# A change to a kernel

A Trainium2 kernel in raw Bass. Each change is traced through the code before it is run; then its result is given, and at the end why.

## The inputs

From the reference program:

~~~python
kernel_name = 'mk_adaln_ffn_d2_seqx_r4_058f0b'
~~~

The reference program's inputs, by name, type and shape:

~~~text
x: float32 [32, 64, 1024]
itok_B_0_7: int32 [32]
itok_B_78_3631: int32 [32]
L0_cond_W: float32 [1024, 1024]
L0_cond_Wr: float32 [8, 1024]
L0_cond_A: float32 [8, 16, 1024]
L0_cond_B: float32 [8, 1024, 16]
L0_ffn_Wq: float32 [64, 1024]
L0_ffn_Wr: float32 [48, 64]
L0_ffn_aux_keys: float32 [256, 64]
L0_ffn_aux_values: float32 [256, 1024]
L0_ffn_Wvd: float32 [64, 1024]
L0_ffn_Wvu: float32 [1024, 64]
L0_ffn_Wu1: float32 [256, 1024]
L0_ffn_bu1: float32 [256]
L0_ffn_Wu2: float32 [1, 256]
L0_ffn_bu2: float32 [1]
L0_ffn_gate_w1: float32 []
L0_ffn_gate_bias: float32 []
L0_ffn_log_rel: float32 [256]
L1_cond_log_dt: float32 [64]
L1_cond_C: float32 [64, 64, 2]
L1_cond_log_A_real: float32 [64, 64]
L1_cond_A_imag: float32 [64, 64]
L1_cond_D: float32 [64]
L1_ffn_c1_w: float32 [16, 1024]
L1_ffn_c2_w: float32 [3584, 16]
L1_ffn_w1: float32 [3584, 1024]
L1_ffn_w2t: float32 [3584, 1024]
~~~

## The kernel

This version passes the check below. Parts that the changes do not touch are left out, as marked.

~~~python
from contextlib import ExitStack
import numpy as np
import concourse.bass as bass
from concourse import mybir
F32 = mybir.dt.float32
F16 = mybir.dt.float16
I32 = mybir.dt.int32
ALU = mybir.AluOpType
ACT = mybir.ActivationFunctionType
AX_X = mybir.AxisListType.X
P = 128
B, H, L = 32, 64, 1024
TOK = B * H
KT = L // P
GT = 512
NG = TOK // GT
TPG = GT // P
BPT = P // H
HPG = H // NG
NE, RK = 8, 16
BOT, RD, NS = 64, 48, 256
UH = 256
SN = 64
TA, TB = 32, 32
RANK, INTER, BLK = 16, 3584, 64
IT = INTER // P
CI = 4
NC = IT // CI
RING = 6
BODY = 3
PAIR = 2 * P
STEP = 2
NT = TOK // P
SPC = NT // STEP
ST = STEP * P
OP = KT // 2
KROWS = L + P
RB = 32
C1R = 80
S_W = 64.0
# ... lines 41 to 68 left out
        self.region, self.words, self.at = region, words, 0
    def take(self, shape, dt=F32, parts=P):
        n = int(np.prod(shape))
        words = n if dt != F16 else (n + 1) // 2
        words = (words + 7) // 8 * 8
        ap = self.region[0:parts, self.at:self.at + words]
        if dt != F32:
            ap = ap.bitcast(dt)
        ap = ap[:, 0:n]
        self.at += words
        assert self.at <= self.words, (self.at, self.words)
        if len(shape) == 2:
            ap = ap.rearrange("p (a b) -> p a b", a=shape[0])
        elif len(shape) == 3:
            ap = ap.rearrange("p (a b c) -> p a b c", a=shape[0], b=shape[1])
        return ap
def build(nc, xT, WT, WrT, AT, BT, WqT, Wr, Wr2T, keysT, valuesT, WvdT, WvuT, Wu1T, packed, Dh, c1P, c2T, w1L, w2, ids,
          lens, out):
    with ExitStack() as ctx:
# ... lines 88 to 92 left out
        AR = ctx.enter_context(nc.sbuf_tensor("AR", [P, WORDS], F32))
        PS = ctx.enter_context(nc.psum_tensor("PS", [P, 8, 512], F32))
        PSH = PS[:, :, :].bitcast(F16)
        kp = [nc.dram_tensor(n, (H, KROWS), F16).ap() for n in ("taps_hi", "taps_lo")]
# ... lines 97 to 102 left out
        fsp = [xr.take([KT, TOK], F16) for _ in range(2)]
# ... lines 104 to 109 left out
        eT = stage[1].rearrange("p (n t) -> p n t", n=2)
        z_at = a.at - 2 * L
        z_all = AR[:, z_at:z_at + TOK]
# ... lines 113 to 122 left out
        ones = sq[:, 0:P]
# ... lines 124 to 126 left out
        kf = hg32[0:TA, :].rearrange("p (h b) -> p h b", h=HPG)
        hgsp = [a.take([GT], F16) for _ in range(2)]
        ksp = [a.take([HPG, TB], F16, TA) for _ in range(2)]
        qT = a.take([GT])
        MK = a.take([2 * NS])
        AV = a.take([2, 2 * BOT])
# ... lines 133 to 143 left out
        gate = a.take([12, NT])
# ... lines 145 to 148 left out
        Dall = a.take([H], F32, TA)
        c = Arena(AR, WORDS)
        c.at = u1_at
        wvu32 = c.take([L])
# ... lines 153 to 163 left out
        w2_at = f.at
        w2r = [f.take([RING, L], F16) for _ in range(2)]
        m_at = f.at
        msp = [f.take([2, CI, ST], F16) for _ in range(2)]
        a1s = f.take([TOK], F16, C1R)
        c2s = f.take([INTER], F16, C1R)
        mk_at = f.at
        mtok = [f.take([2, CI * P], F16) for _ in range(2)]
        mk = f.take([2, CI * P], F16)
        fst = [f.take([512]) for _ in range(2)]
        m32 = f.take([CI * P])
        bm = f.take([BLK // 8])
        idF = f.take([P], F16)
        nk_i = f.take([NT], I32)
# ... lines 178 to 189 stand in the diff
        ymask = f2.take([KT, 2 * B])
        s_x = sem("x_loaded")
# ... lines 192 to 196 left out
        s_fold = sem("folded_operands_loaded")
        s_xh = sem("x_hi_made")
        s_xl = sem("x_lo_made")
        s_pre = sem("prep_product")
        s_prev = sem("prep_evacuated")
# ... lines 202 to 219 left out
        s_u = sem("uncertainty_hidden_ready")
# ... lines 221 to 226 left out
        s_str = sem("token_sums_read")
# ... lines 228 to 232 left out
        s_k = sem("taps_ready")
        s_kc = sem("taps_split")
        s_kst = sem("taps_stored")
# ... lines 236 to 239 left out
        s_wvu = sem("Wvu_loaded")
        s_var = sem("variance_ready")
        s_lv = sem("log_variance_ready")
        s_lvs = sem("log_variance_sums_ready")
# ... lines 244 to 246 left out
        s_ulp = sem("x1_lo_made_by_gpsimd")
# ... lines 248 to 251 left out
        s_gsum = sem("log_var_summed")
# ... lines 253 to 262 left out
        s_zc = sem("memory_reading_copied")
# ... lines 264 to 266 left out
        s_ul = sem("x1_lo_made")
# ... lines 268 to 270 left out
        s_cv = sem("head_convolved")
# ... lines 272 to 277 left out
        s_a1 = sem("rank_product_ready")
        s_a1h = sem("rank_hi_made")
        s_a1l = sem("rank_lo_made")
# ... lines 281 to 291 left out
        START = 4
# ... lines 293 to 299 left out
        pieces += [
            (Bsp[0], Bsp[1], BT, [L], S_W),
            (Qsp[0][:, :, 0:BOT], Qsp[1][:, :, 0:BOT], WqT.rearrange("(k p) e -> p k e", p=P), [KT, BOT], 1.0),
# ... lines 303 to 306 left out
        NPC = len(pieces)
        N_A = 2
# ... lines 309 to 314 stand in the diff
            s = stage[n % 4][:, 0:int(np.prod(shape))]
            return s.rearrange("p (a b) -> p a b", a=shape[0]) if len(shape) == 2 else s
        def head_of(x, h, n):
            v = x.rearrange("p k (b h) -> p k h b", h=H)
            return v[:, :, bass.ds(h, n), :] if n > 1 else v[:, :, bass.ds(h, 1), :].rearrange("p k c b -> p k (c b)")
# ... lines 320 to 322 left out
        small_loads = [(cst, packed), (Dall[TA - 1:TA, :], Dh)]
# ... lines 324 to 329 left out
        NSM = len(small_loads)
# ... lines 331 to 345 left out
        def chunk_pieces(s, phase, last=False):
# ... lines 347 to 372 left out
        KST_FIRST, KST_GROUP = 32, 32 * HPG
        def tap_rows(i, g, hh):
            src = kp[i][bass.ds(g * HPG + hh, 1), 0:L]
# ... lines 376 to 378 left out
        def _(sp):
            xv = xT.rearrange("(k p) t -> p k t", p=P)
            ov = out.rearrange("(k p) t -> p k t", p=P)
            for n, (hi, lo, src, shape, _) in enumerate(pieces):
                if n == N_A:
                    for k in range(0, KT, 2):
                        sp.dma_start(OUT[:, k:k + 2, 0:GT], xv[:, k:k + 2, 0:GT]).then_inc(s_xp[k // 2], 16)
                if n >= 4:
# ... lines 387 to 392 stand in the diff
            sp.wait_ge(s_pre, 3)
            sp.wait_ge(s_prev, PREV)
            with sp.Fori(0, NG - 1) as g:
                sp.wait_ge(s_xh, XP + g)
                sp.dma_start(OUT[:, :, tok(g + 1)], xv[:, :, tok(g + 1)]).then_inc(s_x, 16)
                sp.wait_ge(s_kc, START + 2 * g + 2)
# ... lines 399 to 411 stand in the diff
            sp.dma_start(id32, packed[:, C_ID:C_ID + P], allow_slow_non_contiguous=True).then_inc(s_lenl, 16)
            sp.wait_ge(s_kst, 32 + 32 * HPG * NG)
            def toeplitz(h, i):
                for j in range(2):
                    src = kp[j][bass.ds(h, 1), 0:L]
                    src = bass.AP(tensor=src.tensor, offset=src.offset, ap=[[1, P], [1, L]])
                    sp.dma_start(toep[i][j], src).then_inc(s_tp[i], 16)
            def piece(n, par, dst, src, first=False):
                if not first:
                    sp.wait_ge(s_fhi, n - 1)
                    sp.wait_ge(s_flo, n - 1)
                sp.dma_start(dst, src).then_inc(s_fst[par], 16)
# ... lines 424 to 428 left out
            def heads(q, pieces_of):
                for i in range(8):
                    if i in (0, 4):
                        pieces_of(q, i // 4)
                    sp.wait_ge(s_cv, 8 * q + i + 1)
                    toeplitz(8 * q + 4 + i, i % 4)
            def w1_piece(q, par):
                src = w1L[0:1, 0:P, 0:512]
                at = (q // 2) * (P * KT * PAIR) + (2 * (q % 2) + par) * 512
                src = bass.AP(tensor=src.tensor, offset=src.offset + at, ap=[[KT * PAIR, P], [1, 512]])
# ... lines 439 to 469 left out
        def _(pe):
            def mm3(dst, lhs, rhs, k, n, more=False):
                (lh, ll), (rh, rl) = lhs, rhs
                pe.matmul(dst, lh, rh, start=(k == 0), stop=False)
                pe.matmul(dst, lh, rl, start=False, stop=False)
                return pe.matmul(dst, ll, rh, start=False, stop=(k == n - 1 and not more))
            def fold():
                pe.wait_ge(s_fold, 16 * (NSF - NSM))
                pe.matmul(PS[0:RD, 4, 0:NS], fold_wr2, fold_keys, start=True, stop=True).then_inc(s_pre, 1)
                for n in range(2):
                    for k in range(KT):
                        mm = pe.matmul(PS[:, 4, NS + BOT * n:NS + BOT * n + BOT], vT[:, k, n * P:n * P + P], vdT[k],
                                       start=(k == 0), stop=(k == KT - 1))
                mm.then_inc(s_pre, 1)
            def fold_router():
                pe.wait_ge(s_prev, 4)
                pe.matmul(PS[0:BOT, 4, 0:NS], fold_wr, fold_rk, start=True, stop=True).then_inc(s_pre, 1)
                pe.wait_ge(s_prev, PREV)
            def read_memory(g, part):
                if part < 2:
# ... lines 490 to 492 left out
                    for t in range(2 * part, 2 * part + 2):
                        for n in range(2):
                            at = ((t % 2) * 2 + n) * P
                            mm = pe.transpose(PS[:, 6, at:at + P], e_g[:, t, n * P:n * P + P], ident)
                    mm.then_inc(s_eT, 1)
# ... lines 498 to 504 stand in the diff
                    if is_first and k % 2 == 0:
                        pe.wait_ge(s_xh, k // 2 + 1)
                        pe.wait_ge(s_xl, k // 2 + 1)
                def base(o, ks=range(KT)):
                    for k in ks:
                        mm3(PS[:, h_bank(o, is_first), :], [w[:, k, o * P:o * P + P] for w in Wsp],
                            [x[:, k, :] for x in xsp], k, KT, more=True)
                def lora(o):
                    dst = PS[:, h_bank(o, is_first), :]
# ... lines 514 to 516 left out
                    pe.matmul(dst, bl, gh, start=False, stop=True).then_inc(s_base, 1)
                def logits():
                    for t in range(TPG):
                        for k in range(KT):
                            mm = mm3(PS[:, 0, NE * t:NE * t + NE], [x[:, k, t * P:t * P + P] for x in xsp],
                                     [w[:, k, :] for w in Rsp], k, KT)
                    mm.then_inc(s_lg, 1)
                def down(ks=range(KT)):
                    for k in ks:
                        mm = mm3(PS[:, 1, :], [w[:, k, :] for w in Asp], [x[:, k, :] for x in xsp], k, KT)
                    if k == KT - 1:
                        mm.then_inc(s_ha, 1)
                def turn_gates():
                    pe.wait_ge(s_gx, g + 1)
                    for t in range(TPG):
                        mm = pe.transpose(PS[:, 4, t * P:t * P + P], Gx[:, t * P:t * P + P], ident)
                    mm.then_inc(s_gT, 1)
                if is_first:
                    pe.wait_ge(s_shi, N_A)
                    pe.wait_ge(s_slo, N_A)
# ... lines 537 to 539 left out
                    logits()
                    for k in range(KT):
                        pe.wait_ge(s_shi, N_A + k + 1)
# ... lines 543 to 549 stand in the diff
                    pe.wait_ge(s_slo, NPC)
                    turn_gates()
# ... lines 552 to 559 left out
                else:
# ... lines 561 to 565 left out
                    for o in range(KT):
                        pe.wait_ge(s_hev, START + KT * g + o - 1)
                        base(o)
                        if o == 0:
                            turn_gates()
                            continue
                        if o == 1:
                            pe.wait_ge(s_hgh, g + 1)
                            pe.wait_ge(s_hgl, g + 1)
                            lora(0)
# ... lines 576 to 591 stand in the diff
                    mm.then_inc(s_u, 1)
                pe.wait_ge(s_qT, g + 1)
                def scores(t):
                    pe.wait_ge(s_scr, START + TPG * g + t - 1)
                    pe.matmul(PS[:, 1 + 3 * (t % 2), :], qT[0:BOT, t * P:t * P + P], MK[0:BOT, :],
# ... lines 597 to 600 left out
                for h in range(HPG):
                    mm = pe.matmul(PS[0:TA, 5, h * TB:h * TB + TB], ph[1][:, h, :], ph[0][:, h, :], start=True, stop=True)
                mm.then_inc(s_k, 1)
                pe.wait_ge(s_sq, START + 2 * KT * g + 2 * KT)
                pe.wait_ge(s_gl, START + 2 * g + 2)
                for t in range(TPG):
# ... lines 607 to 610 left out
                    mm = pe.matmul(PS[:, 6, 8 + t:9 + t], gl[:, 1, c], wu2s[:, 1:2], start=False, stop=True)
                mm.then_inc(s_st, 1)
                scores(2)
                scores(3)
            group(0, is_first=True)
# ... lines 616 to 627 stand in the diff
            pe.wait_ge(s_wh, 1)
            pe.wait_ge(s_wl, 1)
            with pe.Fori(0, NG) as g:
                pe.wait_ge(s_zh, g + 1)
                pe.wait_ge(s_zl, g + 1)
                for o in range(KT):
                    pe.wait_ge(s_x1, START + KT * g + o - 3)
                    z = zsp[:, bass.ds(g, 1), :].rearrange("p a t -> p (a t)")
                    pe.matmul(PS[:, 4 + o % 4, :], wvu[0][:, o * P:o * P + P], z, start=True, stop=False)
# ... lines 637 to 644 stand in the diff
                    if i % 2 == 0:
                        pe.wait_ge(s_y, START + 4 * q + pair - 3)
                    pe.wait_ge(s_tp[i % 4], 32 * (2 * q + i // 4 + 1))
                    bank = PS[:, pair, :].rearrange("p (i c b) -> p i c b", i=KT, c=2)
                    for d in range(KT):
                        dst = bank[:, d:KT, i % 2, :]
                        th, tl = [t[:, (KT - 1 - d) * P:(KT - d) * P] for t in toep[i % 4]]
                        uh, ul = [head_of(u[:, 0:KT - d, :], q * 8 + i, 1) for u in fsp]
                        pe.matmul(dst, th, uh, start=(d == 0), stop=False)
                        pe.matmul(dst, th, ul, start=False, stop=False)
                        mm = pe.matmul(dst, tl, uh, start=False, stop=(d == KT - 1))
                    mm.then_inc(s_cv, 1)
            pe.wait_ge(s_fhi, N_C1)
# ... lines 658 to 670 stand in the diff
                if not first(n):
                    pe.wait_ge(s_mk, STEP * n + t - 1)
                T = STEP * j + t
                pe.matmul(PS[:, t, :], a1s[:, T * P:T * P + P], c2s[:, bass.ds(s * CI * P, CI * P)],
                          start=True, stop=True).then_inc(s_in, 1)
            def hidden(n, phase, j, t):
# ... lines 677 to 679 left out
                dst = PS[:, 2 + t, :]
# ... lines 681 to 694 left out
                pe.matmul(dst, yl, wh, start=False, stop=True).then_inc(s_g1, 1)
            def turn(n, t):
# ... lines 697 to 700 left out
                for part in range(2):
                    for i in range(CI):
                        at = (part * CI + i) * P
                        mm = pe.transpose(PSH[:, 4 + t, at:at + P], mtok[t][:, part, i * P:i * P + P], idF)
                mm.then_inc(s_mT, 1)
            pe.wait_ge(s_fhi, N_C2)
# ... lines 707 to 718 stand in the diff
                    wrap = (j + 1) // SPC
                    nj, nphase = (j + 1) % SPC, (phase + wrap) % BODY
                    more = not (last and wrap)
# ... lines 722 to 725 left out
                    for o in range(KT):
# ... lines 727 to 731 left out
                        dst = PS[:, 6 + o // 2 % 2, (o % 2) * ST:(o % 2) * ST + ST]
                        for k in range(CI):
                            r = (CI * phase + k) % RING
                            mm = mm3(dst, [w[:, r, o * P:o * P + P] for w in w2r], [msp[j % 2][:, part, k, :] for part in range(2)],
                                     k, CI)
                        if o % 2:
                            mm.then_inc(s_o, 1)
# ... lines 739 to 745 left out
            with pe.Fori(0, NC - BODY, BODY) as s:
                for j in range(BODY):
                    chunk(s + j, j)
            chunk(NC - 1, (NC - 1) % BODY, last=True)
        @block.scalar
        def _(act):
# ... lines 752 to 759 stand in the diff
                act.activation(hi, staged(n, shape), ACT.Copy, scale=scale).then_inc(s_shi, 1)
            def folded():
                act.wait_ge(s_pre, 2)
                act.activation(fold_rk, PS[0:RD, 4, 0:NS], ACT.Copy).then_inc(s_prev, 1)
                act.activation(MK[0:BOT, NS:2 * NS], fold_keys, ACT.Copy, scale=BOT ** -0.5).then_inc(s_prev, 1)
                for i in range(2):
                    act.activation(AV[:, :, BOT * i:BOT * i + BOT], PS[:, 4, NS:NS + 2 * BOT].rearrange("p (n c) -> p n c", n=2),
                                   ACT.Copy).then_inc(s_prev, 1)
            hi_piece(0)
            hi_piece(1)
            for n in range(N_A, NPC):
                if n == N_A:
                    for k in range(0, KT, 2):
# ... lines 773 to 792 stand in the diff
                act.wait_ge(s_gT, g + 1)
                act.activation(gTs, PS[:, 4, :], ACT.Copy).then_inc(s_gTs, 1)
                act.wait_ge(s_hg, g + 1)
                act.activation(hgsp[0], hg32, ACT.Copy).then_inc(s_hgh, 1)
                for o in range(KT):
# ... lines 798 to 800 left out
                    act.activation(h32[:, o % 2, :], PS[:, h_bank(o, is_first), :], ACT.Copy, scale=1.0 / S_W).then_inc(s_hev, 1)
                    act.wait_ge(s_hev, START + KT * g + o + 1)
                    act.activation(hsp[0][:, o, :], h32[:, o % 2, :], ACT.Copy).then_inc(s_hh, 1)
                    if not is_first and o in (2, 3):
# ... lines 805 to 811 stand in the diff
                        for i in range(2):
                            act.activation(mg[i], mg[i], ACT.Exp).then_inc(s_phd, 1)
                if not last:
                    act.wait_ge(s_x, 16 * g + 16)
                    act.activation(xsp[0], OUT[:, :, tok(g + 1)], ACT.Copy).then_inc(s_xh, 1)
                act.wait_ge(s_q, g + 1)
                act.activation(qT[0:BOT + 1, :], PS[0:BOT + 1, 5, :], ACT.Copy).then_inc(s_qT, 1)
                for n in range(2):
                    act.wait_ge(s_u, 2 * g + n + 1)
                    act.activation(gl[:, n, :], PS[:, 6 + n, :], ACT.Gelu_apprx_tanh, bias=bu1s[:, n:n + 1]).then_inc(s_gl, 1)
                for t in range(TPG):
                    act.wait_ge(s_t, TPG * g + t + 1)
                    at = bass.ds(TPG * g + t, 1)
                    act.activation(e_g[:, t, :], tm, ACT.Exp, bias=nm[:, t % 2:t % 2 + 1],
                                   accum_out=seall[:, at]).then_inc(s_e, 1)
                    if t == 1 and last:
                        act.wait_ge(s_var, 1)
                        act.activation(gate[:, 2, :], gate[:, 1, :], ACT.Ln, bias=1.0).then_inc(s_lv, 1)
                        act.activation(gate[:, 4, :], st[:, 2, :], ACT.Sigmoid, bias=scal[:, 0:1]).then_inc(s_lv, 1)
# ... lines 831 to 837 left out
            act.wait_ge(s_wvu, 32)
            act.activation(wvu[0], wvu32, ACT.Copy, scale=S_W).then_inc(s_wh, 1)
            act.wait_ge(s_un, 1)
            act.activation(gate[:, 7, :], gate[:, 6, :], ACT.Sigmoid, bias=scal[:, 2:3], scale=scal[:, 1:2]).then_inc(s_sg, 1)
            def high_memory(g):
# ... lines 843 to 854 stand in the diff
            def piece(n, par, dst, src, scale):
                act.wait_ge(s_fst[par], 8 * (n - par) + 16)
                act.activation(dst, src, ACT.Copy, scale=scale).then_inc(s_fhi, 1)
            for n in range(N_C1):
                piece(n, n, c1s[0][:, 4 * n:4 * n + 4, :], fst[n][:, 0:4 * C1R].rearrange("p (k c) -> p k c", k=4), S_W)
# ... lines 860 to 864 left out
            def convolved(q, pieces_of):
                for pair in range(4):
                    act.wait_ge(s_y, START + 4 * q + pair + 1)
                    act.activation(head_of(fsp[0], q * 8 + pair * 2, 2), y32[:, pair % 2, :].rearrange("p (k c b) -> p k c b", k=KT, c=2),
                                   ACT.Copy).then_inc(s_yh, 1)
                    if pair % 2:
                        pieces_of(q, pair // 2)
            with act.Fori(0, 4) as q:
                convolved(q, w1_piece)
            with act.Fori(4, 8) as q:
                convolved(q, c2_piece)
# ... lines 876 to 884 stand in the diff
                    act.wait_ge(s_mT, STEP * n + t - 1)
                act.activation(mtok[t][:, 0, :], m32, ACT.Copy, scale=1.0 / S_W).then_inc(s_mh, 1)
            def turned(n, t, buf):
                act.wait_ge(s_mT, STEP * n + t + 1)
                if not first(n):
# ... lines 890 to 903 stand in the diff
                what = chunk_pieces(s, phase, last)
                def pieces_of(js):
                    for j in js:
                        if j >= len(what):
                            continue
# ... lines 909 to 916 left out
                        ring, _, at = what[j]
# ... lines 918 to 936 left out
        def _(dve):
            done = [0]
            def step(ins):
                ins.then_inc(s_dve, 1)
                done[0] += 1
                dve.wait_ge(s_dve, done[0])
            dve.memset(zpad, 0.0).then_inc(s_pz, 1)
            dve.memset(Dall, 0.0).then_inc(s_pz, 1)
            def lo_piece(n):
                hi, lo, _, shape, scale = pieces[n]
# ... lines 947 to 956 left out
            dve.memset(Qsp[0][:, :, BOT:BOT + 1], 1.0).then_inc(s_dve, 1)
            dve.memset(Qsp[1][:, :, BOT:BOT + 1], 0.0).then_inc(s_one, 1)
            done[0] = 1
            dve.wait_ge(s_small, 16 * NSM)
# ... lines 961 to 966 left out
            for n in range(N_A + KT, NPC):
# ... lines 968 to 970 left out
            def wide(ap, n):
                return ap.unsqueeze(2).broadcast_to([P, TPG, n])
# ... lines 973 to 978 stand in the diff
                   .then_inc(s_str, 1)
            def variances():
                dve.wait_ge(s_str, START + NG)
                dve.wait_ge(s_sq, START + 2 * KT * NG)
                dve.wait_ge(s_kst, KST_FIRST)
                step(dve.memset(ones, 1.0))
                step(dve.tensor_scalar(gate[:, 0, :], st[:, 0, :], 1.0 / L, None, ALU.mult))
                step(dve.tensor_tensor(gate[:, 1, :], gate[:, 0, :], gate[:, 0, :], ALU.mult))
                dve.scalar_tensor_tensor(out=gate[:, 1, :], in0=st[:, 1, :], scalar=1.0 / L, in1=gate[:, 1, :], op0=ALU.mult,
                                         op1=ALU.subtract).then_inc(s_var, 1)
            def group(g, last=False):
# ... lines 990 to 1020 left out
                dve.tensor_tensor(hgsp[1], hg32, hgsp[0], ALU.subtract).then_inc(s_hgl, 1)
                for o in range(KT):
                    dve.wait_ge(s_hh, KT * g + o + 1)
                    dve.tensor_tensor(hsp[1][:, o, :], h32[:, o % 2, :], hsp[0][:, o, :], ALU.subtract).then_inc(s_hl, 1)
                    dve.tensor_tensor(OUT[:, o, tok(g)], OUT[:, o, tok(g)], h32[:, o % 2, :], ALU.add).then_inc(s_oadd, 1)
                if not last:
                    dve.wait_ge(s_xh, XP + g + 1)
                    dve.tensor_tensor(xsp[1], OUT[:, :, tok(g + 1)], xsp[0], ALU.subtract).then_inc(s_xl, 1)
                for t in range(TPG):
                    dve.wait_ge(s_sc, TPG * g + t + 1)
                    dve.tensor_tensor(SA.rearrange("p (a n) -> p a n", a=2), PS[:, 1 + 3 * (t % 2), :].rearrange("p (a n) -> p a n", a=2),
                                      lrel.unsqueeze(1).broadcast_to([P, 2, NS]), ALU.add).then_inc(s_scr, 1)
# ... lines 1033 to 1037 left out
                    step(dve.scalar_tensor_tensor(out=tm, in0=tm, scalar=-BIG, in1=SA[:, NS:2 * NS], op0=ALU.mult, op1=ALU.add))
                    dve.tensor_reduce(nm[:, t % 2:t % 2 + 1], tm, AX_X, ALU.max, negate=True).then_inc(s_t, 1)
                    if t == 1:
                        token_sums(g)
                        if last:
                            variances()
# ... lines 1044 to 1061 stand in the diff
            step(dve.tensor_scalar(gate[:, 5, :], gate[:, 5, :], 0.0, 5.0, ALU.max, ALU.min))
            step(dve.tensor_scalar(gate[:, 6, :], gate[:, 5, :], -0.5, 1.0 / 1.5, ALU.add, ALU.mult))
            dve.tensor_scalar(gate[:, 6, :], gate[:, 6, :], 0.0, 1.0, ALU.max, ALU.min).then_inc(s_un, 1)
            dve.wait_ge(s_sg, 1)
            step(dve.tensor_scalar(gate[:, 8, :], gate[:, 7, :], 0.05, None, ALU.is_ge))
            step(dve.tensor_tensor(gate[:, 8, :], gate[:, 8, :], gate[:, 7, :], ALU.mult))
            dve.wait_ge(s_e, START + NG * TPG)
            step(dve.reciprocal(gate[:, 9, :], seall))
            step(dve.tensor_tensor(gate[:, 10, :], gate[:, 8, :], gate[:, 9, :], ALU.mult))
            for g in range(NG):
# ... lines 1072 to 1081 stand in the diff
                dve.tensor_tensor(z, z, PS[:, g, :], ALU.mult).then_inc(s_zg, 1)
# ... lines 1083 to 1095 stand in the diff
            dve.wait_ge(s_lenf, 1)
            dve.wait_ge(s_aux, KT * NG)
            for k in range(KT):
                for c in range(2):
                    ins = dve.tensor_scalar(ymask[:, k, c * B:c * B + B], len_f, posF[:, k:k + 1], 1.0 / S_W, ALU.is_gt, ALU.mult)
# ... lines 1101 to 1107 left out
            def piece(n, lo, src, hi, scale):
                dve.wait_ge(s_fhi, n + 1)
                dve.scalar_tensor_tensor(out=lo, in0=src, scalar=scale, in1=hi, op0=ALU.mult, op1=ALU.subtract).then_inc(s_flo, 1)
# ... lines 1111 to 1141 left out
            with dve.Fori(0, 4) as q:
                convolved(q, w1_piece)
            with dve.Fori(4, 8) as q:
                convolved(q, c2_piece)
            def first_w2(j):
# ... lines 1147 to 1156 stand in the diff
                dve.wait_ge(s_in, STEP * n + t + 1)
                if not first(n) or t:
# ... lines 1159 to 1171 left out
                                         op1=ALU.mult).then_inc(s_m, 1)
            def low(n, t):
# ... lines 1174 to 1190 stand in the diff
                    for j in js:
                        if j < len(what):
                            ring, _, at = what[j]
                            hi, lo = [ring_slot(part, ring, at) for part in range(2)]
                            piece(N_W2 + PPC * s + j, lo, fst[j % 2], hi, S_W)
                for j in range(SPC):
# ... lines 1197 to 1199 left out
                    def add(a):
                        dve.wait_ge(s_o, START + OP * n + a + 1)
                        c = OUT[:, 2 * a:2 * a + 2, j * ST:j * ST + ST]
                        dve.scalar_tensor_tensor(out=c, in0=PS[:, 6 + a % 2, :].rearrange("p (o t) -> p o t", o=2),
                                                 scalar=1.0 / S_W, in1=c, op0=ALU.mult, op1=ALU.add).then_inc(s_oa, 1)
# ... lines 1205 to 1226 left out
        def _(pool):
            done = [0]
            def step(ins):
                ins.then_inc(s_pool, 1)
                done[0] += 1
                pool.wait_ge(s_pool, done[0])
# ... lines 1233 to 1298 left out
            def group(g):
# ... lines 1300 to 1331 left out
                pool.tensor_tensor(EA, EA, EB, ALU.add).then_inc(s_L, 1)
                pool.wait_ge(s_k, g + 1)
# ... lines 1334 to 1340 stand in the diff
def kernel(**inputs):
    import concourse.bacc as _bacc
    from concourse.bass_utils import run_bass_kernel_spmd as _run
    v = {k: np.asarray(a) for k, a in inputs.items()}
    def turned(w):
        return w.reshape(-1, KT, P)[:, :, ::-1].reshape(-1, L)
# ... lines 1347 to 1393 left out
~~~

## The check

Each version is built for the chip and then run in the instruction-level simulator with its race detector on. The run must end, and the outputs must be finite and agree with the reference within bounds. A version can fail by a data race, a semaphore race, a deadlock, NaN or inf, wrong values, a read of memory that it has not written, or a refusal by the build. The simulator fills memory that was never written with NaN and refuses most reads of bytes that still belong to an earlier tile.

## Change 1, to the kernel above

~~~diff
--- before.py
+++ after.py
@@ -178,12 +178,14 @@
         f2 = Arena(AR, WORDS)
         f2.at = w2_at
         toep = [[f2.take([L], F16) for _ in range(2)] for _ in range(4)]
-        c1s = [f2.take([KT, C1R], F16) for _ in range(2)]
         id32 = f2.take([P])
         len_i = f2.take([B], I32)
         len_f = f2.take([B])
         posF = f2.take([KT])
         nkf = f2.take([2, NT])
+        f2.at = w2_at + (RING + RING - 2) * L // 2
+        c1s = [f2.take([KT, C1R], F16) for _ in range(2)]
+        assert f2.at <= m_at
         f2.at = m_at
         y32 = f2.take([2, KT * 2 * B])
         f2.at = mk_at
@@ -309,6 +311,8 @@
         XP = KT // 2
         BANK0 = [2, 3, 5, 6, 7, 2, 3, 2]
         WIDE = 5
+        DVE_LO = (0, 3, 6)
+        assert KT - 1 not in DVE_LO
         def h_bank(o, is_first):
             return BANK0[o] if is_first else 2 + o % 2
         def staged(n, shape):
@@ -387,6 +391,9 @@
                     sp.wait_ge(s_shi, n - 3)
                     sp.wait_ge(s_slo, n - 3)
                 sp.dma_start(staged(n, shape), src).then_inc(s_stage[n % 4], 16)
+                if n == N_A + 3:
+                    for dst, fold_src in small_loads[NSM:]:
+                        sp.dma_start(dst, fold_src, allow_slow_non_contiguous=True).then_inc(s_fold, 16)
             sp.wait_ge(s_pz, 2)
             for i in range(2):
                 sp.dma_start(kp[i][:, L:KROWS], zpad[0:H, :]).then_inc(s_kst, 16)
@@ -399,13 +406,13 @@
                 for i in range(2):
                     for hh in range(HPG):
                         sp.dma_start(tap_rows(i, g, hh), ksp[i][:, hh, :]).then_inc(s_kst, 16)
+            sp.wait_ge(s_u, 2 * NG)
+            for i in range(2):
+                sp.dma_start(wvu32[BOT * i:BOT * i + BOT, :], WvuT).then_inc(s_wvu, 16)
             sp.wait_ge(s_kc, START + 2 * NG)
             for i in range(2):
                 for hh in range(HPG):
                     sp.dma_start(tap_rows(i, NG - 1, hh), ksp[i][:, hh, :]).then_inc(s_kst, 16)
-            sp.wait_ge(s_u, 2 * NG)
-            for i in range(2):
-                sp.dma_start(wvu32[BOT * i:BOT * i + BOT, :], WvuT).then_inc(s_wvu, 16)
             sp.wait_ge(s_aux, KT * NG)
             sp.dma_start(len_i, lens.partition_broadcast(P)).then_inc(s_lenl, 16)
             sp.dma_start(posF, packed[:, C_POS:C_POS + KT], allow_slow_non_contiguous=True).then_inc(s_lenl, 16)
@@ -498,7 +505,7 @@
                     return
                 pe.wait_ge(s_eTs, 2 * g + 2)
                 for n in range(2):
-                    mm = pe.matmul(PS[:, 5, :], AV[:, n, :], eT[:, n, :], start=(n == 0), stop=(n == 1))
+                    mm = pe.matmul(PS[:, 7, :], AV[:, n, :], eT[:, n, :], start=(n == 0), stop=(n == 1))
                 mm.then_inc(s_z, 1)
             def group(g, is_first=False):
                 def x_split(k):
@@ -543,7 +550,7 @@
                         pe.wait_ge(s_slo, N_A + k + 1)
                         for o in range(WIDE):
                             base(o, [k])
-                        if k == 2:
+                        if k == 5:
                             fold()
                     fold_router()
                     pe.wait_ge(s_shi, NPC)
@@ -576,16 +583,17 @@
                         lora(o)
                         if o == 2:
                             pe.wait_ge(s_str, START + g)
-                            pe.wait_ge(s_kc, START + 2 * g)
                         if 2 <= o < 5:
                             read_memory(g - 1, o - 2)
                 pe.wait_ge(s_one, 1)
-                pe.wait_ge(s_zc, g)
+                pe.wait_ge(s_kc, START + 2 * g)
                 for k in range(KT):
                     pe.wait_ge(s_hh, KT * g + k + 1)
                     pe.wait_ge(s_hl, KT * g + k + 1)
                     mm = mm3(PS[0:BOT + 1, 5, :], [w[:, k, :] for w in Qsp], [x[:, k, :] for x in hsp], k, KT)
                 mm.then_inc(s_q, 1)
+                if not is_first:
+                    pe.wait_ge(s_zc, g)
                 for n in range(2):
                     for k in range(KT):
                         mm = mm3(PS[:, 6 + n, :], [w[:, k, n * P:n * P + P] for w in U1], [x[:, k, :] for x in hsp], k, KT)
@@ -616,12 +624,11 @@
             with pe.Fori(1, NG - 1) as g:
                 group(g)
             group(NG - 1)
-            pe.wait_ge(s_str, START + NG)
-            pe.wait_ge(s_kc, START + 2 * NG)
+            pe.wait_ge(s_lvs, 1)
+            pe.matmul(PS[:, 3, 0:1], ones, gate[:, 3, 0:1], start=True, stop=True).then_inc(s_gsum, 1)
             for part in range(3):
                 read_memory(NG - 1, part)
-            pe.wait_ge(s_lvs, 1)
-            pe.matmul(PS[:, 7, 0:1], ones, gate[:, 3, 0:1], start=True, stop=True).then_inc(s_gsum, 1)
+            pe.wait_ge(s_kc, START + 2 * NG)
             for g in range(NG):
                 pe.wait_ge(s_dg, g + 1)
                 pe.matmul(PS[:, g, :], ones, diag[g].rearrange("p t c -> p (t c)"), start=True, stop=True).then_inc(s_gb, 1)
@@ -637,8 +644,8 @@
                     pe.matmul(PS[:, 4 + o % 4, :], wvu[1][0:BOT, o * P:o * P + P], z[0:BOT, :], start=False, stop=True)\
                       .then_inc(s_aux, 1)
             pe.wait_ge(s_uh, KT * NG)
-            pe.wait_ge(s_ul, KT * NG // 4)
-            pe.wait_ge(s_ulp, 3 * KT * NG // 4)
+            pe.wait_ge(s_ul, len(DVE_LO) * NG)
+            pe.wait_ge(s_ulp, (KT - len(DVE_LO)) * NG)
             with pe.Fori(0, H // 8) as q:
                 for i in range(8):
                     pair = i // 2
@@ -658,13 +665,13 @@
             pe.wait_ge(s_flo, N_C1)
             pe.wait_ge(s_yh, START + H // 2)
             pe.wait_ge(s_yl, START + H // 2)
-            with pe.Fori(0, NG // 2) as g2:
-                for j in range(2):
-                    pe.wait_ge(s_a1l, START + 2 * g2)
-                    for k in range(KT):
-                        mm = mm3(PS[0:C1R, 4 + j, :], [w[:, k, :] for w in c1s],
-                                 [y[:, k, bass.ds(g2 * 2 * GT + j * GT, GT)] for y in fsp], k, KT)
-                    mm.then_inc(s_a1, 1)
+            def rank_product(g):
+                pe.wait_ge(s_a1l, START + g - 1)
+                for k in range(KT):
+                    mm = mm3(PS[0:C1R, 6 + g % 2, :], [w[:, k, :] for w in c1s], [y[:, k, g * GT:g * GT + GT] for y in fsp], k, KT)
+                mm.then_inc(s_a1, 1)
+            rank_product(0)
+            rank_product(1)
             pe.wait_ge(s_nk, 1)
             tiles = [pe.value_load(nk_i[0:1, t:t + 1], min_val=2, max_val=KT) for t in range(NT)]
             def inter(n, s, j, t):
@@ -707,12 +714,15 @@
             pe.wait_ge(s_flo, N_C2)
             for t in range(STEP):
                 hidden(0, 0, 0, t)
-            pe.wait_ge(s_a1h, NG)
-            pe.wait_ge(s_a1l, START + NG)
+            pe.wait_ge(s_a1h, 1)
+            pe.wait_ge(s_a1l, START + 1)
             for t in range(STEP):
                 inter(0, 0, 0, t)
             for t in range(STEP):
+                rank_product(2 + t)
                 turn(0, t)
+            pe.wait_ge(s_a1h, NG)
+            pe.wait_ge(s_a1l, START + NG)
             def chunk(s, phase, last=False):
                 for j in range(SPC):
                     n = SPC * s + j
@@ -752,8 +762,6 @@
             act.wait_ge(s_pz, 2)
             for dst, src in small_loads[:NSM]:
                 act.dma_start(dst, src, allow_slow_non_contiguous=True).then_inc(s_small, 16)
-            for dst, src in small_loads[NSM:]:
-                act.dma_start(dst, src, allow_slow_non_contiguous=True).then_inc(s_fold, 16)
             def hi_piece(n):
                 hi, _, _, shape, scale = pieces[n]
                 act.wait_ge(s_stage[n % 4], 16 * (n // 4 + 1))
@@ -773,20 +781,20 @@
                         act.wait_ge(s_xp[k // 2], 16)
                         act.activation(xsp[0][:, k:k + 2, :], OUT[:, k:k + 2, 0:GT], ACT.Copy).then_inc(s_xh, 1)
                 hi_piece(n)
-                if n == N_A + KT - 2:
+                if n == N_A + KT:
                     folded()
+            act.wait_ge(s_pre, 3)
+            act.activation(MK[0:BOT, 0:NS], PS[0:BOT, 4, 0:NS], ACT.Copy, scale=RD ** -0.5).then_inc(s_prev, 1)
             act.wait_ge(s_pool, POOL_HALF)
             act.activation(t_[1], t_[1], ACT.Sin, scale=TWO_PI).then_inc(s_rexp, 1)
             act.activation(t_[2], t_[2], ACT.Sin, scale=TWO_PI / 2).then_inc(s_rexp, 1)
-            act.wait_ge(s_pre, 3)
-            act.activation(MK[0:BOT, 0:NS], PS[0:BOT, 4, 0:NS], ACT.Copy, scale=RD ** -0.5).then_inc(s_prev, 1)
             def turned_memory(g, half):
                 act.wait_ge(s_eT, 2 * g + half + 1)
                 act.activation(eT[:, :, half * 2 * P:half * 2 * P + 2 * P].rearrange("p n (t c) -> p n t c", t=2),
                                PS[:, 6, :].rearrange("p (t n c) -> p n t c", t=2, n=2), ACT.Copy).then_inc(s_eTs, 1)
             def reading(g):
                 act.wait_ge(s_z, g + 1)
-                act.activation(z_all[:, bass.ds(g * GT, GT)], PS[:, 5, :], ACT.Copy).then_inc(s_zc, 1)
+                act.activation(z_all[:, bass.ds(g * GT, GT)], PS[:, 7, :], ACT.Copy).then_inc(s_zc, 1)
             def group(g, is_first=False, last=False):
                 act.wait_ge(s_d, g + 1)
                 act.activation(gs[:, 3, :], gs[:, 2, :], ACT.Exp).then_inc(s_ex, 1)
@@ -805,7 +813,7 @@
                         turned_memory(g - 1, o - 2)
                     if not is_first and o == 5:
                         reading(g - 1)
-                    if o == 4:
+                    if o == (KT - 1 if is_first else 4):
                         act.wait_ge(s_ph, g + 1)
                         for i in range(3):
                             act.activation(ph[i], ph[i], ACT.Sin, scale=TWO_PI).then_inc(s_phd, 1)
@@ -843,12 +851,13 @@
                 act.wait_ge(s_zg, g + 1)
                 act.activation(zsp[:, bass.ds(g, 1), :].rearrange("p a t -> p (a t)"), z_all[:, bass.ds(g * GT, GT)],
                                ACT.Copy).then_inc(s_zh, 1)
+            high_memory(0)
             for g in range(NG):
-                high_memory(g)
-            with act.Fori(0, NG) as g:
                 for o in range(KT):
                     act.wait_ge(s_x1, START + KT * g + o + 1)
                     act.activation(fsp[0][:, o, tok(g)], OUT[:, o, tok(g)], ACT.Copy).then_inc(s_uh, 1)
+                    if o == 2 and g + 1 < NG:
+                        high_memory(g + 1)
             act.wait_ge(s_lenl, 48)
             act.activation(idF, id32, ACT.Copy).then_inc(s_idf, 1)
             act.activation(len_f, len_i, ACT.Copy).then_inc(s_lenf, 1)
@@ -876,9 +885,9 @@
             def first_w2(j):
                 tile, half = w2_first[j]
                 piece(N_C2 + j, j % 2, ring_slot(0, 2, tile * L + half * 512), fst[j % 2], S_W)
-            for g in range(NG):
+            def high_rank(g):
                 act.wait_ge(s_a1, g + 1)
-                act.activation(a1s[:, g * GT:g * GT + GT], PS[0:C1R, 4 + g % 2, :], ACT.Copy, scale=1.0 / S_W).then_inc(s_a1h, 1)
+                act.activation(a1s[:, g * GT:g * GT + GT], PS[0:C1R, 6 + g % 2, :], ACT.Copy, scale=1.0 / S_W).then_inc(s_a1h, 1)
             def high(n, t):
                 act.wait_ge(s_m, STEP * n + t + 1)
                 if not first(n):
@@ -890,14 +899,19 @@
                     act.wait_ge(s_o, START + OP * (n - 1))
                 act.activation(msp[buf][:, :, :, t * P:t * P + P],
                                PSH[:, 4 + t, :].rearrange("p (a i c) -> p a i c", a=2, i=CI), ACT.Copy).then_inc(s_mTs, 1)
+            act.wait_ge(s_cv, H)
             first_w2(0)
             first_w2(1)
+            high_rank(0)
+            first_w2(2)
+            high_rank(1)
+            first_w2(3)
             high(0, 0)
-            first_w2(2)
             high(0, 1)
-            first_w2(3)
+            high_rank(2)
             turned(0, 0, 0)
             first_w2(4)
+            high_rank(3)
             turned(0, 1, 0)
             first_w2(5)
             def chunk(s, phase, last=False):
@@ -973,6 +987,15 @@
             def row(ap):
                 return ap.unsqueeze(1).broadcast_to([P, TPG, NE])
             iota = cst[:, C_EXP:C_EXP + NE]
+            def split_taps(g):
+                dve.wait_ge(s_k, g + 1)
+                dve.wait_ge(s_kst, KST_FIRST + g * KST_GROUP)
+                step(dve.tensor_scalar(kf, PS[0:TA, 5, :].rearrange("p (h b) -> p h b", h=HPG), 2.0 * S_W, None, ALU.mult))
+                step(dve.scalar_tensor_tensor(out=kf[:, :, TB - 1], in0=Dall[:, bass.ds(g * HPG, HPG)], scalar=S_W,
+                                              in1=kf[:, :, TB - 1], op0=ALU.mult, op1=ALU.add))
+                dve.tensor_copy(ksp[0], kf).then_inc(s_kc, 1)
+                dve.wait_ge(s_kc, START + 2 * g + 1)
+                dve.tensor_tensor(ksp[1], kf, ksp[0], ALU.subtract).then_inc(s_kc, 1)
             def token_sums(g):
                 dve.wait_ge(s_st, g + 1)
                 dve.tensor_copy(st[:, :, bass.ds(TPG * g, TPG)], PS[:, 6, 0:3 * TPG].rearrange("p (a t) -> p a t", a=3))\
@@ -1044,18 +1067,12 @@
                     if t == 2 and last:
                         dve.wait_ge(s_lv, 2)
                         dve.tensor_reduce(gate[:, 3, 0:1], gate[:, 2, :], AX_X, ALU.add).then_inc(s_lvs, 1)
-                dve.wait_ge(s_k, g + 1)
-                dve.wait_ge(s_kst, KST_FIRST + g * KST_GROUP)
-                step(dve.tensor_scalar(kf, PS[0:TA, 5, :].rearrange("p (h b) -> p h b", h=HPG), 2.0 * S_W, None, ALU.mult))
-                step(dve.scalar_tensor_tensor(out=kf[:, :, TB - 1], in0=Dall[:, bass.ds(g * HPG, HPG)], scalar=S_W,
-                                              in1=kf[:, :, TB - 1], op0=ALU.mult, op1=ALU.add))
-                dve.tensor_copy(ksp[0], kf).then_inc(s_kc, 1)
-                dve.wait_ge(s_kc, START + 2 * g + 1)
-                dve.tensor_tensor(ksp[1], kf, ksp[0], ALU.subtract).then_inc(s_kc, 1)
+                if not last:
+                    split_taps(g)
             for g in range(NG):
                 group(g, last=(g == NG - 1))
             dve.wait_ge(s_gsum, 1)
-            step(dve.tensor_scalar(gate[:, 3, 1:2], PS[:, 7, 0:1], 1.0 / TOK, 1e-6, ALU.mult, ALU.add))
+            step(dve.tensor_scalar(gate[:, 3, 1:2], PS[:, 3, 0:1], 1.0 / TOK, 1e-6, ALU.mult, ALU.add))
             step(dve.reciprocal(gate[:, 3, 2:3], gate[:, 3, 1:2]))
             step(dve.tensor_scalar(gate[:, 5, :], gate[:, 2, :], gate[:, 3, 2:3], 0.5, ALU.mult, ALU.mult))
             step(dve.scalar_tensor_tensor(out=gate[:, 5, :], in0=gate[:, 4, :], scalar=2.5, in1=gate[:, 5, :], op0=ALU.mult, op1=ALU.add))
@@ -1072,10 +1089,11 @@
                 dve.tensor_tensor(diag[g], ident.unsqueeze(1).broadcast_to([P, TPG, P]),
                                   gate[:, 10, TPG * g:TPG * g + TPG].unsqueeze(2).broadcast_to([P, TPG, P]), ALU.mult)\
                    .then_inc(s_dg, 1)
+            split_taps(NG - 1)
             dve.wait_ge(s_wh, 1)
             dve.scalar_tensor_tensor(out=wvu[1][0:BOT, :], in0=wvu32[0:BOT, :], scalar=S_W, in1=wvu[0][0:BOT, :], op0=ALU.mult,
                                      op1=ALU.subtract).then_inc(s_wl, 1)
-            for g in range(NG):
+            def gated_memory(g):
                 dve.wait_ge(s_gb, g + 1)
                 dve.wait_ge(s_zc, g + 1)
                 z = z_all[:, g * GT:g * GT + GT]
@@ -1083,13 +1101,18 @@
                 dve.wait_ge(s_zh, g + 1)
                 dve.wait_ge(s_zg, g + 1)
                 dve.tensor_tensor(zsp[BOT:2 * BOT, g, :], z[BOT:2 * BOT, :], zsp[BOT:2 * BOT, g, :], ALU.subtract).then_inc(s_zl, 1)
-            with dve.Fori(0, NG) as g:
+            gated_memory(0)
+            for g in range(NG):
                 for o in range(KT):
                     dve.wait_ge(s_aux, KT * g + o + 1)
                     dve.scalar_tensor_tensor(out=OUT[:, o, tok(g)], in0=PS[:, 4 + o % 4, :], scalar=1.0 / S_W, in1=OUT[:, o, tok(g)],
                                              op0=ALU.mult, op1=ALU.add).then_inc(s_x1, 1)
-                    if o % 4 == 2:
-                        k = o - 2
+                    if o == 2 and g + 1 < NG:
+                        gated_memory(g + 1)
+                    if o in DVE_LO:
+                        continue
+                    if o - 1 in DVE_LO:
+                        k = o - 1
                         dve.wait_ge(s_uh, KT * g + k + 1)
                         dve.tensor_tensor(fsp[1][:, k, tok(g)], OUT[:, k, tok(g)], fsp[0][:, k, tok(g)], ALU.subtract)\
                            .then_inc(s_ul, 1)
@@ -1147,10 +1170,10 @@
                 tile, half = w2_first[j]
                 hi, lo = [ring_slot(part, 2, tile * L + half * 512) for part in range(2)]
                 piece(N_C2 + j, lo, fst[j % 2], hi, S_W)
-            for g in range(NG):
+            def low_rank(g):
                 dve.wait_ge(s_a1h, g + 1)
                 c = a1s[2 * RB:2 * RB + RANK, g * GT:g * GT + GT]
-                dve.scalar_tensor_tensor(out=c, in0=PS[2 * RB:2 * RB + RANK, 4 + g % 2, :], scalar=1.0 / S_W, in1=c,
+                dve.scalar_tensor_tensor(out=c, in0=PS[2 * RB:2 * RB + RANK, 6 + g % 2, :], scalar=1.0 / S_W, in1=c,
                                          op0=ALU.mult, op1=ALU.subtract).then_inc(s_a1l, 1)
             def mask(n, t):
                 sc = PS[:, t, :].rearrange("p (k i) -> p k i", i=BLK)
@@ -1174,17 +1197,22 @@
                 dve.wait_ge(s_mh, STEP * n + t + 1)
                 dve.scalar_tensor_tensor(out=mtok[t][:, 1, :], in0=m32, scalar=1.0 / S_W, in1=mtok[t][:, 0, :], op0=ALU.mult,
                                          op1=ALU.subtract).then_inc(s_ml, 1)
+            first_w2(0)
+            first_w2(1)
+            low_rank(0)
+            first_w2(2)
+            low_rank(1)
+            first_w2(3)
             mask(0, 0)
             mask(0, 1)
-            first_w2(0)
-            first_w2(1)
             masked(0, 0)
             low(0, 0)
-            first_w2(2)
             masked(0, 1)
             low(0, 1)
-            for j in range(3, 6):
-                first_w2(j)
+            low_rank(2)
+            first_w2(4)
+            low_rank(3)
+            first_w2(5)
             def chunk(s, phase, last=False):
                 what = chunk_pieces(s, phase, last)
                 def pieces_of(js):
@@ -1334,7 +1362,7 @@
             for g in range(NG):
                 group(g)
             for g in range(NG):
-                for o in (x for x in range(KT) if x % 4):
+                for o in (x for x in range(KT) if x not in DVE_LO):
                     pool.wait_ge(s_uh, KT * g + o + 1)
                     pool.tensor_tensor(fsp[1][:, o, tok(g)], OUT[:, o, tok(g)], fsp[0][:, o, tok(g)], ALU.subtract)\
                         .then_inc(s_ulp, 1)
~~~

### Trace

**Step 1. The hunks, in order.**
- Layout: `id32`, `len_i`, `len_f`, `posF`, `nkf` move down; `c1s` moves to `w2_at + 5120` words.
- `DVE_LO = (0, 3, 6)` is new.
- SP: fold loads (`s_fold`) move here from ACT, at n = 5. The `wvu32` loads move ahead of the last tap store.
- PE: the memory reading goes from bank 5 to 7; `fold()` from k = 2 to k = 5; the `s_kc` and `s_zc` waits move; the log-variance sum goes from bank 7 to 3; `s_ul`/`s_ulp` totals change; `rank_product` uses banks 6/7 and is split around `inter`/`turn`.
- ACT: `folded()` later; the MK evacuation ahead of two Sins; group 0's phase Sins at o = 7; `high_memory` interleaved; `high_rank` interleaved with `first_w2`; a wait on `s_cv`.
- DVE: `split_taps` is a function, the last call after `diag`; `gated_memory` interleaved; `low_rank` interleaved.
- Pool: low halves for o not in `DVE_LO`.

**Step 2. Layout.** One ring is RING·L fp16 = 3072 words, so `w2r[1]` spans 3072..6144. `toep` takes 8·512 = 4096 words. `id32` now starts at 4096 (slot 2 of `w2r[1]`), and the small buffers end near 4330. `c1s` is 2·320 words, 5120..5760, in slots 4 and 5; the assert `f2.at <= m_at` has 5760 against 6144. Do early W2 writes hit `c1s` while `rank_product(2)` and `(3)` still read it? Chunk 0 uses slots 0..3 (`r = (CI * phase + k) % RING`). The `w2_first` list is left out, but six half-tiles for that chunk stay below slot 4. Slot 4 low halves come from chunk pieces, after `low_rank(3)`, whose `dve.wait_ge(s_a1h, 4)` follows `s_a1` 4. That closes it. The lines that read `nkf` are left out. If tile 2 comes last in the list, its low half is written after `mask(0, 0)`, hence after PE's `s_nk` wait.

**Step 3. Fold timing.** SP issues the fold loads after piece 5, having waited for `s_shi` and `s_slo` at 2. PE reaches `fold()` at k = 5 after `s_shi` 8. ACT runs `folded()` after `hi_piece(10)`, waiting for `s_pre` 2. Is there a cycle? PE's k = 6, 7 need `s_shi` 9 and 10, both before `folded()`. SP's piece 10 needs counts of 7. `fold_router` waits `s_prev` 4, and `folded()` gives 1 + 1 + 2 = 4. The fifth increment, the MK copy, waits only for `s_pre` 3. No cycle. Fold destinations are in left-out lines.

**Step 4. Bank 5 and bank 7 in the groups.** The query product writes bank 5 after `pe.wait_ge(s_kc, START + 2 * g)`: 4 at g = 0 (free), 6 at g = 1, which `split_taps(0)` supplies at the end of DVE's group 0. In group 0 bank 5 was also h for o = 2; PE's `s_hev` wait before `base(7)` follows ACT's reading of it. The reading for g−1 writes bank 7 at o = 4; its earlier content, `gl`, was waited for by `s_gl` before the sums. The `6 + n` hidden products now follow `pe.wait_ge(s_zc, g)`, which ACT gives at o = 5. Banks are clean.

**Step 5. Tail of the groups.** PE waits `s_lvs`, writes bank 3, then reads the last memory. Bank 3 held h for odd o, already evacuated through `s_hev`/`s_hh`. The removed `s_str` wait guarded bank 6; does `s_lvs` cover it? DVE increments `s_lvs` at t = 2, after `variances()` ran `dve.wait_ge(s_str, START + NG)`. It does. DVE's read of bank 3 precedes `s_dg`, which precedes PE's overwrite at g = 3.

**Step 6. Possible deadlock on the late `split_taps(NG - 1)`.** DVE needs `s_gsum` (PE, before the `s_kc` wait), then `s_sg`. ACT gives `s_sg` after `s_wvu` 32. SP's loop needs `s_kc` through group 2 only (4 + 2·2 + 2 = 10), then `s_u` 8, then the Wvu loads. So `s_wvu` no longer needs the last taps, and the chain ends. Bank 5 keeps the tap product until then, since the reading left that bank; aux writes bank 5 only after `s_kc` 12. Does `diag` or `wvu` share bytes with `kf` or `ksp`? The `c` arena's later takes are left out; this stays open.

**Step 7. Interleaved gating.** DVE `gated_memory(0)` gives `s_zg` 1, ACT `high_memory(0)` gives `s_zh` 1, DVE gives `s_zl` 1, PE starts g = 0. At o = 2 DVE has issued its third `s_x1`, then gives `s_zg` 2 and waits `s_zh` 2; ACT gets there after `s_x1` START + 3. At o = 4 DVE wants `s_uh` 4, and ACT resumes after its `high_memory`. At g = 3 neither side calls again. Low halves: DVE at o = 1, 4, 7 makes k = 0, 3, 6, three per group, total 12; Pool makes 1, 2, 4, 5, 7, total 20. These match PE's waits. All `gb` products (banks 0..3) precede the aux products, which use banks 4..7.

`fsp` is now written while `z_all` for later groups is still needed. `z_all` is `AR[:, z_at:...]` and `fsp` comes from `xr`, whose region is in left-out lines. AR must hold the FFN buffers while `fsp` is live, which suggests separate space.

**Step 8. Rank products.** Product 0 waits `s_a1l` 3, product 1 waits 4: both immediate. Product 2 waits 5 and reuses bank 6, after `low_rank(0)`, itself after ACT's reading. Product 3 waits 6, from `low_rank(1)`. `inter(0, …)` reads columns 0..255 of `a1s`, in group 0, guarded by `s_a1h` 1 and `s_a1l` 5. Banks 6/7 return to the down projection only after `s_a1h` 4 and `s_a1l` 8.

Order per engine: ACT does first_w2 0, 1, rank 0, w2 2, rank 1, w2 3, high, high, rank 2, turned 0, w2 4, rank 3, turned 1, w2 5. DVE does w2 0, 1, rank 0, w2 2, rank 1, w2 3, masks, masked/low twice, rank 2, w2 4, rank 3, w2 5. PE does products 0, 1, hidden, inter, product 2, turn 0, product 3, turn 1. ACT's rank 2 needs product 2, after `inter`. Turn 0 needs `low(0, 0)`, which needs only `high(0, 0)`, earlier on ACT. ACT's rank 3 needs product 3, after turn 0. SP's piece 4 needs both counts at N_C2 + 3, piece 5 at N_C2 + 4; w2 0..3 come before the masks. No cycle.

**Step 9. Overwriting `toep`.** ACT's `first_w2(0)` used to follow all rank products; now `act.wait_ge(s_cv, H)` stands there, and `s_cv` ends at 64 = H with the last convolution matmul. DVE's low write follows through `s_fhi`. The Trainium skill says TensorE matmuls complete in program order, so that last increment covers the earlier reads.

**Step 10. Group 0 Sins at o = 7.** ACT waits `s_ph` 1, formerly at o = 4; here the later wait starves none of ACT's work now ahead of it, and PE's tap product comes after the query.

**Step 11. Weighing.** Every printed chain closes. The riskiest new access is the W2 write over `toep` and near `c1s`, closed by `act.wait_ge(s_cv, H)` and the slot offset 5120. What remains is unseen overlap in the arenas (`diag` against `kf`, the new place of `id32` against the last tap store), where a data race or wrong values would be the likeliest failure. The forecast is a pass.

Verdict before the run: it passes the check (chance of passing: 80 in 100).

### Result

The version passed the check.

## Why change 1 passed

A near version deadlocked:

~~~text
DeadlockException: Deadlock detected!
simulate(): machine quiescent with 31 timeline(s) still parked — deadlock:
  core 0 I-11106: parked on SemWait { wait: SyncWait { sync_type: semaphore, id: 155, ant_name: Some("Wvu_loaded"), wait_mode: sem_ge_imm, wait_value: Some(32), wait_reg: None }, receive_overhead_ns: 8 }
  core 0 I-12998: parked on SemWait { wait: SyncWait { sync_type: semaphore, id: 160, ant_name: Some("gate_sigmoid_ready"), wait_mode: sem_ge_imm, wait_value: Some(1), wait_reg: None }, receive_overhead_ns: 7 }
[cut]
~~~

From that version to this one:

~~~diff
--- before.py
+++ after.py
@@ -407,11 +407,11 @@
                     for hh in range(HPG):
                         sp.dma_start(tap_rows(i, g, hh), ksp[i][:, hh, :]).then_inc(s_kst, 16)
+            sp.wait_ge(s_u, 2 * NG)
+            for i in range(2):
+                sp.dma_start(wvu32[BOT * i:BOT * i + BOT, :], WvuT).then_inc(s_wvu, 16)
             sp.wait_ge(s_kc, START + 2 * NG)
             for i in range(2):
                 for hh in range(HPG):
                     sp.dma_start(tap_rows(i, NG - 1, hh), ksp[i][:, hh, :]).then_inc(s_kst, 16)
-            sp.wait_ge(s_u, 2 * NG)
-            for i in range(2):
-                sp.dma_start(wvu32[BOT * i:BOT * i + BOT, :], WvuT).then_inc(s_wvu, 16)
             sp.wait_ge(s_aux, KT * NG)
             sp.dma_start(len_i, lens.partition_broadcast(P)).then_inc(s_lenl, 16)
~~~

The easiest break was postponing `split_taps(NG - 1)` until after the `diag` loop on DVE. There it follows `dve.wait_ge(s_sg, 1)`. ACT raises `s_sg` only after `act.wait_ge(s_wvu, 32)`, and SP raises `s_wvu` with the two `wvu32` loads.

The keeping line is `sp.wait_ge(s_u, 2 * NG)` with those loads, now ahead of `sp.wait_ge(s_kc, START + 2 * NG)`. Before the loads, SP then needs `s_kc` only at 10 (its loop ends with group 2) and `s_u` at 8. Neither needs the last taps.

In the near version SP first waits for `s_kc` 12. The last two increments come from `split_taps(NG - 1)`, so the ring is SP on `s_kc`, DVE on `s_sg`, ACT on `s_wvu`, and back to SP. The message shows two links: a wait for "Wvu_loaded" at 32 (I-11106, likely ACT) and one for "gate_sigmoid_ready" at 1 (I-12998, likely DVE's `s_sg`, whose `sem(...)` line is left out). The SP link is in the cut part or unnamed, but the moved lines supply it.

The two runs, which differ only in the moved lines, bear out the deciding rule: each engine passes its waits in program order, so a load placed behind a wait cannot feed that wait.

The trace in hindsight. The forecast was right. Step 6 decided it: it followed `s_kc`, `s_sg` and `s_wvu` round the engines and closed the ring with "SP's loop needs `s_kc` through group 2 only (4 + 2·2 + 2 = 10)". The near version's deadlock confirms that link.

Step 11 ranked the W2 write over `toep` as riskiest, while the run shows that the Wvu load's place carried the danger Step 6 had closed.

Step 2 guessed the contents of `w2_first`. Steps 6 and 7 left `diag` against `kf` and `fsp` against `z_all` open on left-out lines, and Step 3 left the fold destinations. The pass settles these for the check's inputs in the simulator; a chip run is not run.

To carry over. When a block that raises a semaphore is moved later on one engine, follow each queue that waits for it and list what that queue issues only afterwards; if the moved block's new predecessors need any of it, the queues wait in a ring.
